# A change to a kernel

A Trainium2 kernel in raw Bass. Each change is traced through the code before it is run; then its result is given, and at the end why.

## The inputs

The reference program's inputs, by name, type and shape:

~~~text
x: float32 [32, 256, 256]
ctx_1024: float32 [32, 120, 256]
L0_attn_input_weights: float32 [256, 256]
L0_attn_xis: float32 [256]
L0_attn_proj_matrix: float32 [256, 256]
L0_xattn_Wq: float32 [256, 256]
L0_xattn_bq: float32 [256]
L0_xattn_Wk: float32 [256, 256]
L0_xattn_bk: float32 [256]
L0_xattn_Wv: float32 [256, 256]
L0_xattn_bv: float32 [256]
L0_xattn_Wo: float32 [256, 256]
L0_xattn_bo: float32 [256]
L0_ffn_cn_w1: float32 [256, 256]
L0_ffn_cn_b1: float32 [256]
L0_ffn_cn_w2: float32 [256, 128]
L0_ffn_cn_b2: float32 [128]
L0_ffn_cn_w3: float32 [128, 64]
L0_ffn_cn_b3: float32 [64]
L0_ffn_cn_w4: float32 [64, 1]
L0_ffn_cn_b4: float32 [1]
L0_ffn_gc_w1: float32 [256, 128]
L0_ffn_gc_b1: float32 [128]
L0_ffn_gc_w2: float32 [128, 64]
L0_ffn_gc_b2: float32 [64]
L0_ffn_gc_w3: float32 [64, 1]
L0_ffn_gc_b3: float32 [1]
L0_ffn_adaptive_range: float32 [1]
L1_attn_W_in: float32 [1024, 256]
L1_attn_conv_w: float32 [512, 1, 4]
L1_attn_conv_b: float32 [512]
L1_attn_A_log: float32 [512, 16]
L1_attn_D: float32 [512]
L1_attn_W_out: float32 [256, 512]
L1_ffn_router_w: float32 [256, 8]
L1_ffn_router_b: float32 [8]
L1_ffn_expert_w: float32 [8, 256, 256]
L1_ffn_expert_b: float32 [8, 256]
~~~

## The kernel

This version passes the check below. Parts that the changes do not touch are left out, as marked.

~~~python
from contextlib import ExitStack
import numpy as np
import concourse.bass as bass
from concourse import mybir
F32 = mybir.dt.float32
BF16 = mybir.dt.bfloat16
ALU = mybir.AluOpType
ACT = mybir.ActivationFunctionType
AX = mybir.AxisListType.X
P = 128
B, S, D = 32, 256, 256
KEYS = 120
HEADS, DK = 16, 16
NB = 2
G = B // NB
T = NB * S
NT = T // P
DC = D // P
HC = HEADS // DC
DV = DK + 1
INNER, STATES, TAPS = 512, 16, 4
IC = INNER // P
PAD = TAPS - 1
EXPERTS = 8
# ... lines 25 to 50 left out
for _name, _n in [("xis", DC), ("bq", DC), ("bk", DC), ("cn_b1", 2), ("cn_b2", 1), ("cn_b3", 1), ("cn_b4", 1),
# ... lines 52 to 63 left out
    "gc_w1": (P, DC * 128), "gc_w2": (P, 64), "gc_w3": (64, P),
    "winT": (P, DC * 2 * INNER), "woutT": (P, IC * D),
    "router_w": (P, DC * EXPERTS), "expert_w": (P, DC * EXPERTS * D), "expert_b": (EXPERTS, D),
    "columns": (P, N_COLUMNS), "rows": (P, N_ROWS), "ident": (P, P),
}
class Signal:
# ... lines 70 to 76 stand in the diff
    def start(self, eng, g):
        self.eng, self.g, self.n = eng, g, 0
    def then(self, ins):
        self.n += 1
        return ins.then_inc(self.sem, 1)
    def settle(self, behind=0):
        self.eng.wait_ge(self.sem, self.at(self.g, self.n - behind))
    def link(self, ins):
        self.then(ins)
        self.settle()
# ... lines 87 to 92 stand in the diff
        def sem(name, per=1, head=0):
            return Signal(ctx.enter_context(nc.semaphore(name)), per, head)
        def chain(name, per):
            return Chain(ctx.enter_context(nc.semaphore(name)), per)
        bank = [ctx.enter_context(nc.psum_tensor(f"bank{i}", [P, 512], F32)) for i in range(8)]
        W = {name: sb("w_" + name, list(shape)) for name, shape in WEIGHTS.items()}
        def col(name, k=0, rows=P):
            at = COLUMNS[name][0] + k
            return W["columns"][0:rows, at:at + 1]
# ... lines 102 to 117 left out
        half_b4 = sb("half_b4", [P, 1])
# ... lines 119 to 123 left out
        head_rows = sb("head_rows16", [2 * HEADS, HEADS, KEYS], BF16)
        ident16 = sb("ident16", [P, P], BF16)
        x0 = sb("x0", [P, NT, D])
        x0T = sb("x0T", [P, DC, T])
        ctxT = sb("ctxT", [P, DC, NB * KEYS])
# ... lines 129 to 134 left out
        vals = sb("vals", [KEYS, NB, HEADS, DV])
        qT = sb("qT", [P, DC, T])
        smax = sb("smax", [P, NT, HEADS])
        smax_hi = sb("smax_hi", [P, NT, 2, HEADS], BF16)
        smax_rest = sb("smax_rest", [P, NT, HEADS])
        smaxT = sb("smaxT", [2 * HEADS, T], BF16)
        probs = sb("probs", [KEYS, 4, 2, S])
        wsum = sb("wsum", [P, NT, HEADS])
        ctxn = feats[:, :, :].rearrange("p c (t h d) -> p (c t) h d", t=2, h=HEADS)
# ... lines 144 to 150 left out
        def in_spare(k, n, rows=P):
            return spare[0:rows, k * NB * S:(k + n) * NB * S]
        h1 = in_spare(0, 2).rearrange("p (b r s) -> p b r s", b=NB, r=2)
        h2 = in_spare(2, 1).rearrange("p (b s) -> p b s", b=NB)
        h3 = in_spare(3, 1, 64).rearrange("p (b s) -> p b s", b=NB)
        gate = in_spare(4, 1).rearrange("p (b s) -> p b s", b=NB)
        couple = in_spare(5, 1).rearrange("p (b s) -> p b s", b=NB)
        turn = sq[:, :, :].rearrange("p c (b s) -> p c b s", b=NB)
        xpad = sb("xpad", [P, IC, NB, PAD + S])
# ... lines 160 to 164 left out
        a_ring = sb("a_ring", [P, RING, NB, S])
        state = sb("state", [P, 3, T])
        ysum = sb("ysum", [P, 2, T])
        yT = xpad[:, :, :, PAD:PAD + S]
        ctxTb = sb("ctxTb", [P, DC, NB * KEYS])
        ctxb = sb("ctxb", [KEYS, NB, D])
# ... lines 171 to 184 left out
        class Norm:
            def __init__(self, name, x, xT):
# ... lines 187 to 191 left out
                self.xT = xT
# ... lines 193 to 198 left out
                if xT is not None:
# ... lines 200 to 204 left out
        n1, n2, n3 = Norm("ln1", x12, x12T), Norm("ln2", x12, x12T), Norm("ln3", x3, x3T)
        n4, n5, n6 = Norm("ln4", x45, x45T), Norm("ln5", x45, x45T), Norm("ln6", x6, None)
        x1b, acc = x12, x6
        loaded_w = sem("loaded_w")
        loaded_x = sem("loaded_x", 3 * 16)
        loaded_ctx = sem("loaded_ctx", 2 * 16)
        stored = sem("stored", 16, 1)
# ... lines 212 to 234 left out
        logits_ready = sem("logits_ready", NB * HEADS // 2)
        probs_ready = sem("probs_ready", NB * HEADS // 2)
        pv_ready = sem("pv_ready", NB * HEADS // 2)
# ... lines 238 to 246 left out
        CYC = 3 * NB
        l1_psum = sem("l1_psum", CYC)
        l1_ready = sem("l1_ready", 2 * CYC)
        l2_psum = sem("l2_psum", CYC)
        l2_ready = sem("l2_ready", CYC)
        l3_psum = sem("l3_psum", CYC)
        l3_ready = sem("l3_ready", CYC)
        l4_psum = sem("l4_psum", CYC)
        gate_ready = sem("gate_ready", CYC)
        cyc_chain = chain("cyc_chain", 3 * CYC)
        z_ready = sem("z_ready", 2 * CYC, 1)
# ... lines 258 to 265 left out
        delta_ready = sem("delta_ready", IC)
        STEPS = IC * STATES
        decay_ready = sem("decay_ready", STEPS)
        scanned = chain("scanned", len(PLAN))
# ... lines 270 to 281 left out
        MOE = NT * EXPERTS // 2
        expert_ready = sem("expert_ready", MOE)
        acc_start = sem("acc_start", 2)
        expert_added = sem("expert_added", 2 * MOE, 1)
# ... lines 286 to 301 left out
        def norm_rstd(a, n, g):
            a.wait_ge(n.var_ready.sem, n.var_ready.at(g, 1))
            a.activation(n.logv[:, :], n.mv[:, :, 1], ACT.Ln, bias=eps[:, :]).then_inc(n.log_ready.sem, 1)
            a.wait_ge(n.log_ready.sem, n.log_ready.at(g, 1))
            a.activation(n.rstd[:, :], n.logv[:, :], ACT.Exp, scale=-0.5).then_inc(n.rstd_ready.sem, 1)
# ... lines 307 to 311 left out
        def norm_turn(pe, n, g, banks):
            for c in range(DC):
                for t in range(NT):
                    pe.wait_ge(n.x_ready.sem, n.x_ready.at(g, t + 1))
                    last = pe.transpose(banks[c][:, t * P:(t + 1) * P], n.x[:, t, c * P:(c + 1) * P], ident[:, :])
                last.then_inc(n.turned.sem, 1)
        def norm_copy(a, n, g, banks):
            for c in range(DC):
                a.wait_ge(n.turned.sem, n.turned.at(g, c + 1))
                a.copy(n.xT[:, c, :], banks[c][:, :]).then_inc(n.xT_ready.sem, 1)
        def tiles(bank_, half=None):
            return bank_[:, :].rearrange("p (t d) -> p t d", t=2)
        OUT = [bank[2], bank[3]]
        TURN = [bank[4], bank[5]]
        MB = [bank[6], bank[7]]
        def added_after(s):
            return 4 * (s // 2) + 3 + s % 2
        block = ctx.enter_context(nc.Block())
        @block.sync
        def _(sp):
# ... lines 332 to 344 stand in the diff
                sp.wait_ge(v_psum.sem, v_psum.at(g, 1))
                sp.sem_inc(held.sem, 1)
                sp.wait_ge(kT_psum.sem, kT_psum.at(g, 1))
                sp.sem_inc(held.sem, 1)
            def back_free(g):
                sp.wait_ge(n5.sub_ready.sem, n5.sub_ready.at(g, 2))
                sp.sem_inc(held.sem, 1)
# ... lines 352 to 369 stand in the diff
            store(G - 1)
            sp.wait_ge(stored.sem, stored.at(G, 0))
        @block.tensor
        def _(pe):
            def mm(o, l, r, start, stop):
                return pe.matmul(o, l, r, start=start, stop=stop)
            def setup():
                pe.wait_ge(loaded_w.sem, 16 * (len(W) + 1))
                pe.wait_ge(const_v.sem, const_v.per)
                pe.wait_ge(const_p.sem, 3)
                for r in range(DC):
                    for c in range(DC):
                        mm(bank[r][:, 0:D], rf_scaled[:, c, r * P:(r + 1) * P], rfwT[:, c, :], c == 0, False)
                    mm(bank[r][:, 0:D], rf_norm[:, r * P:(r + 1) * P], rf_sqsum[:, :], False, True)\
                        .then_inc(const_t.sem, 1)
            def rfs(g):
                pe.wait_ge(loaded_x.sem, loaded_x.at(g, 48))
                pe.wait_ge(sqsum_ready.sem, sqsum_ready.at(g, 1))
                for r in range(DC):
                    for c in range(DC):
                        mm(bank[r][:, :], rf_scaled[:, c, r * P:(r + 1) * P], x0T[:, c, :], c == 0, False)
                    mm(bank[r][:, :], rf_norm[:, r * P:(r + 1) * P], sqsum[:, :], False, True)\
                        .then_inc(dots_ready.sem, 1)
            def project(g, n, ready, lhsT, rhs, k, banks, wait_each=None):
                if wait_each is None:
                    pe.wait_ge(ready.sem, ready.at(g, ready.per))
# ... lines 396 to 401 left out
            def key_values(g):
                pe.wait_ge(feats_ready.sem, feats_ready.at(g, DC))
                for e in range(DC):
                    for c in range(DC):
                        last = mm(bank[0][:, e * 240:(e + 1) * 240], wk[:, c, e * P:(e + 1) * P], ctxT[:, c, :],
                                  c == 0, c == DC - 1)
                last.then_inc(kT_psum.sem, 1)
                for b in range(NB):
                    for c in range(DC):
                        last = mm(bank[1][0:KEYS, b * D:(b + 1) * D], ctxT[:, c, b * KEYS:(b + 1) * KEYS],
                                  wv[:, c, :], c == 0, c == DC - 1)
                last.then_inc(v_psum.sem, 1)
            def queries(g):
                pe.wait_ge(n1.xT_ready.sem, n1.xT_ready.at(g, DC))
                pe.wait_ge(n1.sum_ready.sem, n1.sum_ready.at(g, 2))
                for e in range(DC):
                    for c in range(DC):
                        last = mm(bank[2 + e][:, :], wq[:, c, e * P:(e + 1) * P], n1.xT[:, c, :], c == 0, c == DC - 1)
                    last.then_inc(q_psum.sem, 1)
            def scores(g, s0, s1):
                pe.wait_ge(vals_ready.sem, vals_ready.at(g, NB))
                for s in range(s0, s1):
# ... lines 424 to 429 left out
                    for half in range(2):
                        last = mm(bank[2 * pair + half][:, 0:480], qT[:, e, t * P:(t + 1) * P],
                                  kmask[:, t // 2, e, 4 * half:4 * half + 4, :], True, True)
                    last.then_inc(scores_ready.sem, 1)
            def turn_maxima(g):
                pe.wait_ge(hi_ready.sem, hi_ready.at(g, 1))
                pe.wait_ge(n1.xT_ready.sem, n1.xT_ready.at(g, DC))
                smaxT_bank = bank[4][0:2 * HEADS, 0:T // 2].bitcast(BF16)
# ... lines 438 to 441 left out
            def weigh(g, s):
                b, pair = divmod(s, HEADS // 2)
# ... lines 444 to 447 left out
                for k in range(2):
                    h = 2 * pair + k
                    dst = bank[s % 4][0:KEYS, k * S:(k + 1) * S]
                    mm(dst, kmask[:, b, h // HC, h % HC, :], qT[:, h // HC, b * S:(b + 1) * S], True, False)
                    last = mm(dst, head_rows[:, h, :], smaxT[:, b * S:(b + 1) * S], False, True)
                last.then_inc(logits_ready.sem, 1)
            def mix(g, s):
                b, pair = divmod(s, HEADS // 2)
# ... lines 456 to 458 left out
                for q in range(2):
                    for k in range(2):
                        h = 2 * pair + k
                        last = mm(bank[4 + q][:, h * DV:(h + 1) * DV], probs[:, s % 4, k, q * P:(q + 1) * P],
                                  vals[:, b, h, :], True, True)
                last.then_inc(pv_ready.sem, 1)
            def attend(g, s0, s1):
                for s in range(s0, s1):
                    if s < NB * HEADS // 2:
                        weigh(g, s)
                    if s >= 2:
                        mix(g, s - 2)
            def output(g):
                pe.wait_ge(probs_ready.sem, probs_ready.at(g, NB * HEADS // 2))
                for c in range(DC):
                    for t in range(NT):
                        pe.wait_ge(ctxn_ready.sem, ctxn_ready.at(g, t + 1))
                        last = pe.transpose(bank[c][:, t * P:(t + 1) * P],
                                            ctxn[:, t, c * HC:(c + 1) * HC, :].rearrange("p h d -> p (h d)"),
                                            ident[:, :])
                    last.then_inc(ctxn_turned.sem, 1)
                project(g, n2, ctxnT_ready, ctxnT, wo, DC, OUT)
            def glob(g):
                z = bank[0]
                pe.wait_ge(zsum_ready.sem, zsum_ready.at(g, DC))
                for c in range(DC):
                    last = mm(z[:, 0:NB], gc_w1[:, c, :], zsum[:, c, :], c == 0, c == DC - 1)
                last.then_inc(glob_psum.sem, 1)
                pe.wait_ge(glob_ready.sem, glob_ready.at(g, 1))
# ... lines 488 to 499 stand in the diff
                        for c in range(DC):
# ... lines 501 to 521 stand in the diff
                for t in range(NT):
                    pe.wait_ge(z_ready.sem, z_ready.at(g, 2 * (CYC - NB) + 2 * (t // 2) + 2))
                    for c in range(DC):
                        last = pe.transpose(OUT[t // 2][:, t % 2 * D + c * P:t % 2 * D + (c + 1) * P],
                                            n2.xT[:, c, t * P:(t + 1) * P], ident[:, :])
                    if t % 2:
                        last.then_inc(n3.sub_ready.sem, 1)
            def mamba_in(g, b):
# ... lines 530 to 532 left out
                for j in range(2 * IC):
                    if j >= 2:
                        pe.wait_ge(in_read.sem, in_read.at(g, j - 1))
                    for c in range(DC):
                        last = mm(MB[j % 2][:, :], winT[:, c, j * P:(j + 1) * P], n3.xT[:, c, :], c == 0, c == DC - 1)
# ... lines 538 to 547 left out
            def gated_in(g):
                pe.wait_ge(n4.xT_ready.sem, n4.xT_ready.at(g, DC))
                pe.wait_ge(loaded_ctx.sem, loaded_ctx.at(g, 32))
                for b in range(NB):
                    for c in range(DC):
                        last = mm(MB[0][0:KEYS, b * S:(b + 1) * S], ctxTb[:, c, b * KEYS:(b + 1) * KEYS],
                                  n4.xT[:, c, b * S:(b + 1) * S], c == 0, c == DC - 1)
                last.then_inc(u_psum.sem, 1)
            def gated_out(g, m):
# ... lines 557 to 559 left out
                for t in range(NT):
                    last = mm(MB[t // 2][:, t % 2 * D:t % 2 * D + D], uu[:, t * P:(t + 1) * P],
                              ctxb[:, t // 2, :], True, True)
                    if t % 2:
                        last.then_inc(n5.sub_ready.sem, 1)
            def router(g):
                pe.wait_ge(n5.xT_ready.sem, n5.xT_ready.at(g, DC))
                for t in range(NT):
                    for c in range(DC):
                        last = mm(MB[0][:, t * EXPERTS:(t + 1) * EXPERTS], n5.xT[:, c, t * P:(t + 1) * P],
# ... lines 570 to 582 left out
            def experts(g, s0, s1):
                for s in range(s0, s1):
                    pair, t = s // NT, s % NT
                    if s >= 2:
                        pe.wait_ge(expert_added.sem, expert_added.at(g, added_after(s - 2)))
                    else:
                        pe.wait_ge(acc_start.sem, acc_start.at(g, 2))
                    for c in range(DC):
                        last = mm(MB[s % 2][:, :], n5.xT[:, c, t * P:(t + 1) * P],
                                  expert_w[:, c, pair * 2 * D:(pair + 1) * 2 * D], c == 0, c == DC - 1)
                    last.then_inc(expert_ready.sem, 1)
            def turn(f, m, b):
# ... lines 595 to 604 left out
                if b is not None:
                    norm_turn(pe, n5, b, MB)
                    router(b)
                if f is not None:
                    norm_turn(pe, n1, f, TURN)
                    queries(f)
                if b is not None:
                    expert_bias(b)
                for k in range(4):
                    if f is not None:
                        scores(f, 2 * k, 2 * k + 2)
                    if b is not None:
# ... lines 617 to 641 stand in the diff
                    mamba_out(m)
                    norm_turn(pe, n4, m, [bank[0], bank[1]])
                if f is not None:
                    norm_turn(pe, n3, f, TURN)
            setup()
            dots_ready.start_ahead(pe)
            pe.wait_ge(const_a.sem, 4)
# ... lines 649 to 655 stand in the diff
        def _(v):
            def setup():
                const_v.start(v, 0)
                for k in range(RING):
                    const_v.then(v.memset(a_ring[:, k, :, 0:1], 0.0))
                const_v.then(v.memset(xpad[:, :, :, 0:PAD], 0.0))
# ... lines 662 to 673 left out
                const_v.then(v.tensor_scalar(half_b4[:, :], col("cn_b4"), 0.5, None, ALU.mult))
                const_v.end()
                v.tensor_scalar(half_gb3[:, :], col("gc_b3"), 0.5, None, ALU.mult).then_inc(const_v2.sem, 1)
                v.tensor_scalar(gate_scale[:, :], col("range"), 0.3, col("sign"), ALU.mult, ALU.mult)\
                    .then_inc(const_v2.sem, 1)
                v.tensor_scalar(glob_scale[:, :], col("range"), 0.7, col("sign"), ALU.mult, ALU.mult)\
                    .then_inc(const_v2.sem, 1)
                v.tensor_scalar(base_sign[:, :], col("sign"), 0.1, None, ALU.mult).then_inc(const_v2.sem, 1)
# ... lines 682 to 684 left out
            def ln1_sum(g):
                v.wait_ge(loaded_x.sem, loaded_x.at(g, 48))
                norm_add(v, n1, g, [(tiles(OUT[h]), x0[:, 2 * h:2 * h + 2, :]) for h in range(2)])
                norm_stats(v, n1, g)
            def values(g):
                v.wait_ge(v_psum.sem, v_psum.at(g, 1))
                for b in range(NB):
                    v.tensor_tensor(out=vals[:, b, :, 0:DK],
                                    in0=bank[1][0:KEYS, b * D:(b + 1) * D].rearrange("p (h d) -> p h d", h=HEADS),
                                    in1=row("bv")[0:KEYS, :].rearrange("p (h d) -> p h d", h=HEADS),
                                    op=ALU.add).then_inc(vals_ready.sem, 1)
            def maxima(g, s0, s1):
                for s in range(s0, s1):
                    t, e = divmod(s, DC)
                    v.wait_ge(scores_ready.sem, scores_ready.at(g, s + 1))
                    for half in range(2):
                        h0 = e * HC + 4 * half
                        last = v.tensor_reduce(smax[:, t, h0:h0 + 4],
                                               bank[2 * (s % 2) + half][:, 0:480].rearrange("p (h k) -> p h k", h=4),
# ... lines 704 to 713 left out
            def copy_maxima(g):
                v.wait_ge(smaxT_psum.sem, smaxT_psum.at(g, 1))
                v.tensor_copy(smaxT[:, :], bank[4][0:2 * HEADS, 0:T // 2].bitcast(BF16)).then_inc(smaxT_ready.sem, 1)
            def normalize_context(g, b):
                v.wait_ge(pv_ready.sem, pv_ready.at(g, (b + 1) * HEADS // 2))
                for q in range(2):
                    t = 2 * b + q
                    o = bank[4 + q][:, 0:HEADS * DV].rearrange("p (h d) -> p h d", h=HEADS)
                    att_chain.then(v.reciprocal(wsum[:, t, :], o[:, :, DK]))
                for q in range(2):
                    t = 2 * b + q
                    o = bank[4 + q][:, 0:HEADS * DV].rearrange("p (h d) -> p h d", h=HEADS)
                    v.wait_ge(att_chain.sem, att_chain.at(g, t + 1))
                    v.tensor_tensor(out=ctxn[:, t, :, :], in0=o[:, :, 0:DK],
                                    in1=wsum[:, t, :].unsqueeze(2).to_broadcast([P, HEADS, DK]),
                                    op=ALU.mult).then_inc(ctxn_ready.sem, 1)
            def ln2_sum(g):
                v.wait_ge(x1b_ready.sem, x1b_ready.at(g, 1))
                norm_add(v, n2, g, [(tiles(OUT[h]), x1b[:, 2 * h:2 * h + 2, :]) for h in range(2)])
                norm_stats(v, n2, g)
            def sequence_sums(g):
                for c in range(DC):
                    v.wait_ge(n2.xT_ready.sem, n2.xT_ready.at(g, c + 1))
                    v.tensor_reduce(zsum[:, c, :], n2.xT[:, c, :].rearrange("p (b s) -> p b s", b=NB), AX, ALU.add)\
# ... lines 738 to 743 left out
            def rotate(g, s):
                b = s % NB
                z0 = n2.xT[:, 0, b * S:(b + 1) * S]
                z1 = n2.xT[:, 1, b * S:(b + 1) * S]
                if s == 0:
                    v.wait_ge(base_ready.sem, base_ready.at(g, 1))
                v.wait_ge(gate_ready.sem, gate_ready.at(g, s + 1))
                cyc_chain.link(v.tensor_scalar(couple[:, b, :], gate[:, b, :], gate_scale[:, :], base[:, b:b + 1],
                                               ALU.mult, ALU.add))
                cyc_chain.then(v.tensor_tensor(out=turn[:, 0, b, :], in0=couple[:, b, :], in1=z1, op=ALU.mult))
                cyc_chain.link(v.tensor_tensor(out=turn[:, 1, b, :], in0=couple[:, b, :], in1=z0, op=ALU.mult))
                v.tensor_tensor(out=z0, in0=z0, in1=turn[:, 0, b, :], op=ALU.add).then_inc(z_ready.sem, 1)
                v.tensor_tensor(out=z1, in0=z1, in1=turn[:, 1, b, :], op=ALU.subtract).then_inc(z_ready.sem, 1)
                if s == CYC - 1:
                    cyc_chain.end()
            def ln3_sum(g):
                norm_add(v, n3, g, [(tiles(OUT[h]), n2.x[:, 2 * h:2 * h + 2, :]) for h in range(2)])
                norm_stats(v, n3, g)
            def convolve(g):
                conv_chain.start(v, g)
                for c0 in range(0, IC, 2):
                    v.wait_ge(in_read.sem, in_read.at(g, c0 + 2))
                    for k in range(TAPS):
                        for c in range(c0, c0 + 2):
                            o = conv[:, c, :].rearrange("p (b s) -> p b s", b=NB)
                            x = xpad[:, c, :, k:k + S]
                            w = col("conv_w", c * TAPS + k)
# ... lines 771 to 784 left out
            def step(g, what, c, n):
# ... lines 786 to 798 left out
                elif what == "mul":
                    scanned.then(v.tensor_tensor(out=total, in0=total, in1=res[:, c, :], op=ALU.mult))
                elif what == "out":
                    scanned.then(v.scalar_tensor_tensor(
                        out=yT[:, c, :, :], in0=total.rearrange("p (b s) -> p b s", b=NB), scalar=col("D", c),
                        in1=xc[:, c, :].rearrange("p (b s) -> p b s", b=NB), op0=ALU.add, op1=ALU.mult))
            def states(g, upto):
                if g is None:
                    return
                if scanned.n is None:
                    scanned.start(v, g)
                while scanned.n < upto:
                    step(g, *PLAN[scanned.n])
                if upto == len(PLAN):
                    scanned.end()
                    scanned.n = None
# ... lines 815 to 821 left out
            def ln5_sum(g):
                norm_add(v, n5, g, [(tiles(MB[h]), n4.x[:, 2 * h:2 * h + 2, :]) for h in range(2)])
                norm_stats(v, n5, g)
# ... lines 825 to 856 left out
            def start_sum(g):
                v.wait_ge(stored.sem, stored.at(g, 0))
# ... lines 859 to 863 left out
            def combine(g, s0, s1):
                for s2 in range(s0 // 2, s1 // 2):
                    pair, t0 = s2 // 2, s2 % 2 * 2
                    for e in range(2):
                        for t in (t0, t0 + 1):
                            s = pair * NT + t
                            done = 4 * s2 + 2 * e + (t - t0)
                            if e == 0:
                                v.wait_ge(expert_ready.sem, expert_ready.at(g, s + 1))
                            if e:
                                v.wait_ge(expert_added.sem, expert_added.at(g, done - 1))
                            elif pair:
                                v.wait_ge(expert_added.sem, expert_added.at(g, done - 5))
                            x = 2 * pair + e
                            v.scalar_tensor_tensor(out=acc[:, t, :], in0=MB[s % 2][:, e * D:(e + 1) * D],
                                                   scalar=weight[:, t, x:x + 1], in1=acc[:, t, :], op0=ALU.mult,
                                                   op1=ALU.add).then_inc(expert_added.sem, 1)
            def ln6_stats(g):
                n = n6
                n.chain.start(v, g)
                v.wait_ge(expert_added.sem, expert_added.at(g, 2 * MOE))
# ... lines 885 to 892 left out
            def ln6_apply(g):
                n = n6
                v.wait_ge(n.rstd_ready.sem, n.rstd_ready.at(g, 1))
                for t in range(NT):
                    v.tensor_scalar(n.x[:, t, :], acc[:, t, :], n.mv[:, t, 0:1], n.rstd[:, t:t + 1],
                                    ALU.subtract, ALU.mult).then_inc(n.x_ready.sem, 1)
            def turn_(f, m, b):
# ... lines 900 to 908 stand in the diff
                    norm_apply(v, n5, b)
                if f is not None:
                    values(f)
                    norm_apply(v, n1, f)
                if b is not None:
                    route(b)
                states(m, 4)
                if b is not None:
                    pick_expert(b)
                states(m, 6)
                if b is not None:
                    start_sum(b)
                states(m, 8)
                for k in range(4):
                    if f is not None:
                        maxima(f, 2 * k, 2 * k + 2)
                    if b is not None and k % 2:
                        combine(b, 2 * (k // 2), 2 * (k // 2) + 2)
                if f is not None:
                    negate_maxima(f)
                states(m, 12)
# ... lines 930 to 964 stand in the diff
                    ln6_apply(b)
                if m is not None:
                    ln4_sum(m)
                if f is not None:
                    ln3_sum(f)
                if m is not None:
                    norm_apply(v, n4, m)
                if f is not None:
                    norm_apply(v, n3, f)
            scanned.n = None
            setup()
            expert_added.start_ahead(v)
            z_ready.start_ahead(v)
# ... lines 978 to 984 stand in the diff
        def _(a):
            def nat():
                a.preload_act_table_set("natural_log_exp_and_others")
            def setup():
                nat()
                a.wait_ge(loaded_w.sem, 16 * (len(W) + 1))
                at, n = COLUMNS["A_log"]
                a.activation(decay[:, :], W["columns"][:, at:at + n], ACT.Exp).then_inc(const_a.sem, 1)
                a.wait_ge(const_v.sem, const_v.per)
                a.wait_ge(const_v2.sem, 5)
                for r in range(DC):
                    a.wait_ge(const_t.sem, DC)
                    a.activation(rf_out[:, r, :], bank[r][:, 0:D], ACT.Exp, bias=rf_bias[:, r:r + 1])\
                        .then_inc(const_a.sem, 1)
                a.activation(g1[:, :], eps[:, :].to_broadcast([P, NB]), ACT.Copy).then_inc(const_a.sem, 1)
            def feat(g):
                for r in range(DC):
                    a.wait_ge(dots_ready.sem, dots_ready.at(g, r + 1))
                    a.activation(feats[:, r, :], bank[r][:, :], ACT.Exp, bias=rf_bias[:, r:r + 1])\
                        .then_inc(feats_ready.sem, 1)
            def keys(g):
                a.wait_ge(kT_psum.sem, kT_psum.at(g, 1))
                for e in range(DC):
                    a.activation(kT[:, e, :], bank[0][:, e * 240:(e + 1) * 240], ACT.Identity, bias=col("bk", e))\
                        .then_inc(kT_ready.sem, 1)
            def queries(g):
                for e in range(DC):
                    a.wait_ge(q_psum.sem, q_psum.at(g, e + 1))
                    a.activation(qT[:, e, :], bank[2 + e][:, :], ACT.Identity, bias=col("bq", e))\
                        .then_inc(qT_ready.sem, 1)
            def softmax(g, s0, s1):
                for s in range(s0, s1):
# ... lines 1017 to 1019 left out
                    a.activation(probs[:, s % 4, :, :].rearrange("p k s -> p (k s)"), bank[s % 4][0:KEYS, :],
                                 ACT.Exp, scale=1.0 / np.sqrt(DK)).then_inc(probs_ready.sem, 1)
            def copy_context(g):
                for c in range(DC):
                    a.wait_ge(ctxn_turned.sem, ctxn_turned.at(g, c + 1))
                    a.copy(ctxnT[:, c, :], bank[c][:, :]).then_inc(ctxnT_ready.sem, 1)
            def global_network(g):
                z = bank[0]
                a.wait_ge(glob_psum.sem, glob_psum.at(g, 1))
                a.activation(g1[:, :], z[:, 0:NB], ACT.Gelu, bias=col("gc_b1"), scale=1.0 / S)\
                    .then_inc(glob_ready.sem, 1)
                a.wait_ge(glob_psum.sem, glob_psum.at(g, 2))
                a.activation(g2[:, :], z[0:64, NB:2 * NB], ACT.Gelu, bias=col("gc_b2", 0, 64))\
                    .then_inc(glob_ready.sem, 1)
# ... lines 1034 to 1064 stand in the diff
                        a.preload_act_table_set("silu_and_others")
                    a.wait_ge(in_psum.sem, in_psum.at(g, j + 1))
                    src = MB[j % 2][:, :]
                    if j < IC:
                        a.copy(xpad[:, j, :, PAD:PAD + S], src.rearrange("p (b s) -> p b s", b=NB))\
                            .then_inc(in_read.sem, 1)
                    else:
                        a.activation(res[:, j - IC, :], src, ACT.Silu).then_inc(in_read.sem, 1)
                for c in range(IC):
                    a.wait_ge(conv_ready.sem, conv_ready.at(g, c + 1))
                    a.activation(xc[:, c, :], conv[:, c, :], ACT.Silu, bias=col("conv_b", c)).then_inc(xc_ready.sem, 1)
            def softplus(g):
                a.wait_ge(xc_ready.sem, xc_ready.at(g, IC))
                a.activation(soft[:, :, :], xc[:, :, :], ACT.Exp, scale=-1.0).then_inc(exp_ready.sem, 1)
                a.wait_ge(exp_ready.sem, exp_ready.at(g, 1))
                a.activation(soft[:, :, :], soft[:, :, :], ACT.Ln, bias=1.0).then_inc(soft_ready.sem, 1)
            decays_done = [0]
            def decays(g, upto):
                if g is None:
                    return
                for k in range(decays_done[0], upto):
                    c = k // STATES
                    if k % STATES == 0:
                        a.wait_ge(delta_ready.sem, delta_ready.at(g, c + 1))
                    if k >= RING:
                        a.wait_ge(scanned.sem, scanned.at(g, AFTER["scan", (k - RING) // STATES,
                                                                   (k - RING) % STATES]))
                    a.activation(a_ring[:, k % RING, :, 1:S],
                                 delta[:, c, :].rearrange("p (b s) -> p b s", b=NB)[:, :, 1:S],
                                 ACT.Exp, scale=decay[:, k:k + 1]).then_inc(decay_ready.sem, 1)
                    if k % STATES == 0:
                        a.activation(xc2[:, c % 2, :], xc[:, c, :], ACT.Square).then_inc(xc2_ready.sem, 1)
                decays_done[0] = upto % STEPS
# ... lines 1098 to 1107 left out
            def gelu():
                a.preload_act_table_set("gelu_and_others")
            def turn_(f, m, b):
# ... lines 1111 to 1114 left out
                nat()
# ... lines 1116 to 1126 left out
                if f is not None:
                    norm_copy(a, n1, f, TURN)
                    queries(f)
                decays(m, 4)
                if b is not None:
                    route(b)
                decays(m, 6)
                if b is not None:
# ... lines 1135 to 1163 stand in the diff
                if b is not None:
                    norm_rstd(a, n6, b)
                if m is not None:
                    norm_rstd(a, n4, m)
                if f is not None:
                    norm_rstd(a, n3, f)
                if m is not None:
                    norm_copy(a, n4, m, [bank[0], bank[1]])
                if f is not None:
                    norm_copy(a, n3, f, TURN)
            setup()
# ... lines 1175 to 1181 stand in the diff
        def _(p):
            def setup():
                p.wait_ge(loaded_w.sem, 16 * (len(W) + 1))
                for c in range(DC):
                    p.tensor_tensor(out=rf_sq[:, c, :], in0=rfwT[:, c, :], in1=rfwT[:, c, :], op=ALU.mult)\
                        .then_inc(const_p.sem, 1)
# ... lines 1188 to 1192 left out
            def norms(g):
                p.wait_ge(loaded_x.sem, loaded_x.at(g, 48))
                p.wait_ge(dots_ready.sem, dots_ready.at(g, 0))
                p.wait_ge(z_ready.sem, z_ready.at(g, 0))
                sq_chain.start(p, g)
                for c in range(DC):
                    sq_chain.then(p.tensor_tensor(out=sq[:, c, :], in0=x0T[:, c, :], in1=x0T[:, c, :], op=ALU.mult))
# ... lines 1200 to 1221 left out
            def turn_(f, m):
                if f is not None:
                    norms(f)
                if m is not None:
                    deltas(m)
                if f is not None:
                    mask_keys(f)
                    add_bias(f)
            setup()
# ... lines 1231 to 1237 stand in the diff
    w = {k: np.asarray(a) for k, a in w.items()}
    def rows_to_chunks(a):
        k = a.shape[0] // P
        return a.reshape(k, P, -1).transpose(1, 0, 2).reshape(P, -1)
    def as_columns(a, n):
        return a.reshape(n, -1).T if a.size > n else np.broadcast_to(a.reshape(1, n), (P, n))
    def padded(a):
        return np.concatenate([a.reshape(-1, 1), np.zeros((P - a.size, 1), a.dtype)])
    cols = {
        "xis": as_columns(w["L0_attn_xis"], DC), "bq": as_columns(w["L0_xattn_bq"], DC),
        "bk": as_columns(w["L0_xattn_bk"], DC), "cn_b1": as_columns(w["L0_ffn_cn_b1"], 2),
        "cn_b2": as_columns(w["L0_ffn_cn_b2"], 1), "cn_b3": padded(w["L0_ffn_cn_b3"]),
# ... lines 1250 to 1260 left out
    head_rows = np.tile(np.repeat(np.eye(HEADS, dtype=mybir.dt.np(BF16)), KEYS, axis=1), (2, 1)).reshape(2 * HEADS, HEADS, KEYS)
    arrays = {
# ... lines 1263 to 1277 left out
        "xT": x.reshape(G, T, DC, P).transpose(0, 3, 2, 1),
        "ctxT": c.reshape(G, NB * KEYS, DC, P).transpose(0, 3, 2, 1),
        "ctx": c.reshape(G, NB, KEYS, D).transpose(0, 2, 1, 3),
    }
    return {n: np.ascontiguousarray(a) for n, a in arrays.items()}
def kernel(**inputs):
# ... lines 1284 to 1292 left out
    return np.asarray(y).reshape(G, P, NT, D).transpose(0, 2, 1, 3).reshape(B, S, D)
~~~

## The check

Each version is built for the chip and then run in the instruction-level simulator with its race detector on. The run must end, and the outputs must be finite and agree with the reference within bounds. A version can fail by a data race, a semaphore race, a deadlock, NaN or inf, wrong values, a read of memory that it has not written, or a refusal by the build. The simulator fills memory that was never written with NaN and refuses most reads of bytes that still belong to an earlier tile. The race detector takes semaphore waits and drains, with what follows from them, as order. Queue order serves between TensorE's matmuls and transposes, except in the row-tile case below; on another engine it does not order a compute instruction's write after an earlier compute instruction's read, whatever the distance. It also counts as data races, when nothing orders them, two engines on one PSUM bank and 32-partition quadrant, reads included; two matmuls from different row tiles of one tiling mode into one bank and quadrant; and two Pool instructions in which different Q7 cores both read or both write the same 16 partitions, the cores being counted from each operand's start partition. A wait on an engine's compute instruction covers its earlier compute instructions. Most reads of SBUF or PSUM bytes last written under another tensor's name are refused, padding included.

## Change 1, to the kernel above

~~~diff
--- before.py
+++ after.py
@@ -70,7 +70,8 @@
     def __init__(self, sem, per, head=0):
         self.sem, self.per, self.head = sem, per, head
     def at(self, g, n):
-        return g * self.per + n + self.head
+        i, ahead = g if isinstance(g, tuple) else (0, g)
+        return i * self.per + (ahead * self.per + n + self.head)
     def start_ahead(self, eng):
         eng.sem_inc(self.sem, self.head)
 class Chain(Signal):
@@ -87,6 +88,7 @@
     def end(self):
         assert self.n == self.per, (self.n, self.per)
 def program(nc, ins, out):
+    nc.disable_value_cache = True
     with ExitStack() as ctx:
         def sb(name, shape, dt=F32):
             return ctx.enter_context(nc.sbuf_tensor(name, shape, dt))
@@ -332,13 +334,15 @@
             for name in W:
                 sp.dma_start(W[name][:, :], ins[name]).then_inc(loaded_w.sem, 16)
             sp.dma_start(head_rows[:, :, :], ins["head_rows"]).then_inc(loaded_w.sem, 16)
+            def at(tensor, g):
+                return tensor[g[0] + g[1]] if isinstance(g, tuple) else tensor[g]
             def load_front(g):
-                sp.dma_start(x0T[:, :, :], ins["xT"][g]).then_inc(loaded_x.sem, 16)
-                sp.dma_start(x0[:, :, :], ins["x"][g]).then_inc(loaded_x.sem, 16)
-                sp.dma_start(ctxT[:, :, :], ins["ctxT"][g]).then_inc(loaded_x.sem, 16)
+                sp.dma_start(x0T[:, :, :], at(ins["xT"], g)).then_inc(loaded_x.sem, 16)
+                sp.dma_start(x0[:, :, :], at(ins["x"], g)).then_inc(loaded_x.sem, 16)
+                sp.dma_start(ctxT[:, :, :], at(ins["ctxT"], g)).then_inc(loaded_x.sem, 16)
             def load_back(g):
-                sp.dma_start(ctxTb[:, :, :], ins["ctxT"][g]).then_inc(loaded_ctx.sem, 16)
-                sp.dma_start(ctxb[:, :, :], ins["ctx"][g]).then_inc(loaded_ctx.sem, 16)
+                sp.dma_start(ctxTb[:, :, :], at(ins["ctxT"], g)).then_inc(loaded_ctx.sem, 16)
+                sp.dma_start(ctxb[:, :, :], at(ins["ctx"], g)).then_inc(loaded_ctx.sem, 16)
             def front_free(g):
                 sp.wait_ge(n1.sum_ready.sem, n1.sum_ready.at(g, 2))
                 sp.sem_inc(held.sem, 1)
@@ -352,18 +356,18 @@
             def store(g):
                 sp.wait_ge(n6.x_ready.sem, n6.x_ready.at(g, NT))
                 sp.sem_inc(held.sem, 1)
-                sp.dma_start(out[g], n6.x[:, :, :]).then_inc(stored.sem, 16)
+                sp.dma_start(at(out, g), n6.x[:, :, :]).then_inc(stored.sem, 16)
             stored.start_ahead(sp)
             load_front(0)
             load_back(0)
             front_free(0)
             load_front(1)
             with sp.Fori(0, G - 2) as i:
-                front_free(i + 1)
-                load_front(i + 2)
-                back_free(i)
-                load_back(i + 1)
-                store(i)
+                front_free((i, 1))
+                load_front((i, 2))
+                back_free((i, 0))
+                load_back((i, 1))
+                store((i, 0))
             back_free(G - 2)
             load_back(G - 1)
             store(G - 2)
@@ -488,12 +492,12 @@
                 mm(z[0:64, NB:2 * NB], W["gc_w2"][:, :], g1[:, :], True, True).then_inc(glob_psum.sem, 1)
                 pe.wait_ge(glob_ready.sem, glob_ready.at(g, 2))
                 mm(z[:, 2 * NB:3 * NB], W["gc_w3"][:, :], g2[:, :], True, True).then_inc(glob_psum.sem, 1)
-            def cycle(g, k):
-                for b in range(NB):
-                    s = k * NB + b
-                    if k:
+            def layer(g, n, s):
+                b = s % NB
+                if n == 1:
+                    if s >= NB:
                         pe.wait_ge(z_ready.sem, z_ready.at(g, 2 * (s - NB) + 2))
-                    elif b == 0:
+                    elif s == 0:
                         pe.wait_ge(glob_ready.sem, glob_ready.at(g, 3))
                         pe.wait_ge(n2.xT_ready.sem, n2.xT_ready.at(g, DC))
                     for r in range(2):
@@ -501,21 +505,18 @@
                             last = mm(bank[b][:, r * S:(r + 1) * S], cn_w1[:, c, r * P:(r + 1) * P],
                                       n2.xT[:, c, b * S:(b + 1) * S], c == 0, c == DC - 1)
                     last.then_inc(l1_psum.sem, 1)
-                for b in range(NB):
-                    s = k * NB + b
+                elif n == 2:
                     pe.wait_ge(l1_ready.sem, l1_ready.at(g, 2 * s + 2))
-                    if k == 0:
+                    if s < NB:
                         pe.wait_ge(n2.sum_ready.sem, n2.sum_ready.at(g, 2))
                     for c in range(2):
                         last = mm(bank[2 + b][:, 0:S], cn_w2[:, c, :], h1[:, b, c, :], c == 0, c == 1)
                     last.then_inc(l2_psum.sem, 1)
-                for b in range(NB):
-                    s = k * NB + b
+                elif n == 3:
                     pe.wait_ge(l2_ready.sem, l2_ready.at(g, s + 1))
                     mm(bank[2 + b][0:64, S:2 * S], W["cn_w3"][:, :], h2[:, b, :], True, True)\
                         .then_inc(l3_psum.sem, 1)
-                for b in range(NB):
-                    s = k * NB + b
+                else:
                     pe.wait_ge(l3_ready.sem, l3_ready.at(g, s + 1))
                     mm(bank[4 + b][:, 0:S], W["cn_w4"][:, :], h3[:, b, :], True, True).then_inc(l4_psum.sem, 1)
             def rotate_back(g):
@@ -617,25 +618,30 @@
                         experts(b, k, k + 1)
                 if f is not None:
                     turn_maxima(f)
-                for k in range(6):
+                if f is not None:
+                    attend(f, 0, NB * HEADS // 2 + 2)
+                    output(f)
+                if b is not None:
+                    experts(b, 4, 8)
+                if f is not None:
+                    norm_turn(pe, n2, f, TURN)
+                if b is not None:
+                    experts(b, 8, 10)
+                if f is not None:
+                    glob(f)
+                for s in range(CYC):
                     if f is not None:
-                        attend(f, 3 * k, 3 * k + 3)
+                        layer(f, 1, s)
+                        if s:
+                            layer(f, 4, s - 1)
                     if b is not None:
-                        experts(b, 4 + k, 5 + k)
-                if f is not None:
-                    output(f)
-                if b is not None:
-                    experts(b, 10, 13)
-                if f is not None:
-                    norm_turn(pe, n2, f, TURN)
-                    glob(f)
-                    for k in range(3):
-                        cycle(f, k)
-                        if b is not None:
-                            experts(b, 13 + k, 14 + k)
+                        experts(b, 10 + s, 11 + s)
+                    if f is not None:
+                        layer(f, 2, s)
+                        layer(f, 3, s)
+                if f is not None:
+                    layer(f, 4, CYC - 1)
                     rotate_back(f)
-                elif b is not None:
-                    experts(b, 13, MOE)
                 if m is not None:
                     if b is not None:
                         pe.wait_ge(expert_added.sem, expert_added.at(b, 2 * MOE))
@@ -649,7 +655,7 @@
             turn(0, None, None)
             turn(1, 0, None)
             with pe.Fori(0, G - 2) as i:
-                turn(i + 2, i + 1, i)
+                turn((i, 2), (i, 1), (i, 0))
             turn(None, G - 1, G - 2)
             turn(None, None, G - 1)
         @block.vector
@@ -900,9 +906,10 @@
                 share = len(PLAN) // 4
                 if b is not None:
                     gated(b)
-                    ln5_sum(b)
                 if m is not None:
                     convolve(m)
+                if b is not None:
+                    ln5_sum(b)
                 if f is not None:
                     ln1_sum(f)
                 if b is not None:
@@ -930,35 +937,38 @@
                 if f is not None:
                     copy_maxima(f)
                 for k in range(6):
-                    states(m, 12 + 8 * (k + 1))
                     if f is not None and k == 3:
                         att_chain.start(v, f)
                         normalize_context(f, 0)
-                    if b is not None and k % 2:
-                        combine(b, 4 + 2 * (k // 2), 6 + 2 * (k // 2))
+                    states(m, 12 + 12 * (k + 1))
                 if f is not None:
                     normalize_context(f, 1)
                     att_chain.end()
-                states(m, 68)
+                states(m, 88)
                 if f is not None:
                     ln2_sum(f)
-                states(m, 72)
+                if b is not None:
+                    combine(b, 4, 6)
+                states(m, 92)
                 if f is not None:
                     norm_apply(v, n2, f)
-                states(m, 76)
-                if b is not None:
-                    combine(b, 10, 12)
+                if b is not None:
+                    combine(b, 6, 8)
+                states(m, 96)
                 if f is not None:
                     sequence_sums(f)
-                    states(m, 80)
+                if b is not None:
+                    combine(b, 8, 10)
+                states(m, 100)
+                if f is not None:
                     global_base(f)
-                    for s in range(CYC):
+                for s in range(CYC):
+                    if f is not None:
                         rotate(f, s)
-                        states(m, 80 + 8 * (s + 1))
-                        if b is not None and s == 1:
-                            combine(b, 12, 14)
-                if b is not None:
-                    combine(b, 12 if f is None else 14, MOE)
+                    if b is not None and s % 2:
+                        combine(b, 9 + s, 11 + s)
+                    states(m, (102, 104, 112, 116, 120, 124)[s])
+                if b is not None:
                     ln6_stats(b)
                 states(m, len(PLAN))
                 if b is not None:
@@ -978,7 +988,7 @@
             turn_(0, None, None)
             turn_(1, 0, None)
             with v.Fori(0, G - 2) as i:
-                turn_(i + 2, i + 1, i)
+                turn_((i, 2), (i, 1), (i, 0))
             turn_(None, G - 1, G - 2)
             turn_(None, None, G - 1)
         @block.scalar
@@ -1034,31 +1044,27 @@
                 a.wait_ge(glob_psum.sem, glob_psum.at(g, 3))
                 a.activation(gt[:, :], z[:, 2 * NB:3 * NB], ACT.Tanh, bias=half_gb3[:, :], scale=0.5)\
                     .then_inc(glob_ready.sem, 1)
-            def network(g, k):
-                if True:
-                    for b in range(NB):
-                        s = k * NB + b
-                        a.wait_ge(l1_psum.sem, l1_psum.at(g, s + 1))
-                        for r in range(2):
-                            a.activation(h1[:, b, r, :], bank[b][:, r * S:(r + 1) * S], ACT.Gelu,
-                                         bias=col("cn_b1", r)).then_inc(l1_ready.sem, 1)
-                    for b in range(NB):
-                        s = k * NB + b
-                        a.wait_ge(l2_psum.sem, l2_psum.at(g, s + 1))
-                        a.activation(h2[:, b, :], bank[2 + b][:, 0:S], ACT.Gelu, bias=col("cn_b2"))\
-                            .then_inc(l2_ready.sem, 1)
-                    for b in range(NB):
-                        s = k * NB + b
-                        a.wait_ge(l3_psum.sem, l3_psum.at(g, s + 1))
-                        a.activation(h3[:, b, :], bank[2 + b][0:64, S:2 * S], ACT.Gelu, bias=col("cn_b3", 0, 64))\
-                            .then_inc(l3_ready.sem, 1)
-                    for b in range(NB):
-                        s = k * NB + b
-                        a.wait_ge(l4_psum.sem, l4_psum.at(g, s + 1))
-                        if k:
-                            a.wait_ge(z_ready.sem, z_ready.at(g, 2 * (s - NB) + 2))
-                        a.activation(gate[:, b, :], bank[4 + b][:, 0:S], ACT.Tanh, bias=half_b4[:, :], scale=0.5)\
-                            .then_inc(gate_ready.sem, 1)
+            def network(g, n, s):
+                b = s % NB
+                if n == 1:
+                    a.wait_ge(l1_psum.sem, l1_psum.at(g, s + 1))
+                    for r in range(2):
+                        a.activation(h1[:, b, r, :], bank[b][:, r * S:(r + 1) * S], ACT.Gelu,
+                                     bias=col("cn_b1", r)).then_inc(l1_ready.sem, 1)
+                elif n == 2:
+                    a.wait_ge(l2_psum.sem, l2_psum.at(g, s + 1))
+                    a.activation(h2[:, b, :], bank[2 + b][:, 0:S], ACT.Gelu, bias=col("cn_b2"))\
+                        .then_inc(l2_ready.sem, 1)
+                elif n == 3:
+                    a.wait_ge(l3_psum.sem, l3_psum.at(g, s + 1))
+                    a.activation(h3[:, b, :], bank[2 + b][0:64, S:2 * S], ACT.Gelu, bias=col("cn_b3", 0, 64))\
+                        .then_inc(l3_ready.sem, 1)
+                else:
+                    a.wait_ge(l4_psum.sem, l4_psum.at(g, s + 1))
+                    if s >= NB:
+                        a.wait_ge(z_ready.sem, z_ready.at(g, 2 * (s - NB) + 2))
+                    a.activation(gate[:, b, :], bank[4 + b][:, 0:S], ACT.Tanh, bias=half_b4[:, :], scale=0.5)\
+                        .then_inc(gate_ready.sem, 1)
             def mamba_in(g):
                 for j in range(2 * IC):
                     if j == IC:
@@ -1135,29 +1141,30 @@
                     copy_weights(b)
                 decays(m, 8)
                 for k in range(8):
-                    decays(m, 8 + 3 * (k + 1))
+                    decays(m, 8 + 9 * (k + 1) // 2)
                     if f is not None:
                         softmax(f, 2 * k, 2 * k + 2)
-                decays(m, 36)
+                decays(m, 48)
                 if f is not None:
                     copy_context(f)
                     norm_rstd(a, n2, f)
-                decays(m, 44)
                 if f is not None:
                     norm_copy(a, n2, f, TURN)
+                decays(m, 56)
+                if f is not None:
                     gelu()
                     global_network(f)
-                    network(f, 0)
-                    if m is not None:
-                        nat()
-                        decays(m, 52)
-                        gelu()
-                    network(f, 1)
-                    if m is not None:
-                        nat()
-                        decays(m, 60)
-                        gelu()
-                    network(f, 2)
+                    for s in range(CYC):
+                        network(f, 1, s)
+                        if s:
+                            network(f, 4, s - 1)
+                        network(f, 2, s)
+                        network(f, 3, s)
+                        if s == 3 and m is not None:
+                            nat()
+                            decays(m, STEPS)
+                            gelu()
+                    network(f, 4, CYC - 1)
                     nat()
                 if m is not None:
                     decays(m, STEPS)
@@ -1175,7 +1182,7 @@
             turn_(0, None, None)
             turn_(1, 0, None)
             with a.Fori(0, G - 2) as i:
-                turn_(i + 2, i + 1, i)
+                turn_((i, 2), (i, 1), (i, 0))
             turn_(None, G - 1, G - 2)
             turn_(None, None, G - 1)
         @block.gpsimd
@@ -1231,7 +1238,7 @@
             turn_(0, None)
             turn_(1, 0)
             with p.Fori(0, G - 2) as i:
-                turn_(i + 2, i + 1)
+                turn_((i, 2), (i, 1))
             turn_(None, G - 1)
 def host_arrays(x, ctx_1024, **w):
     x, c = np.asarray(x), np.asarray(ctx_1024)
~~~

### Trace

1. Hunks in order.
- `Signal.at`: accepts `(i, ahead)`.
- `program`: `nc.disable_value_cache = True`.
- sync: tensor indexing through `at(tensor, g)`; tuples in the `Fori`.
- PE `cycle` becomes `layer(g, n, s)`: banks 0 to 5, signals l1 to l4.
- PE `turn`: attention runs whole; experts 4 to 15 move; layers run skewed by one.
- DVE: `convolve(m)` goes before `ln5_sum(b)`; `states` bounds and `combine` calls move.
- ACT: `network(g, n, s)`; `decays` bounds move; `decays(m, STEPS)` at s == 3.
- Tuples in the four engine loops.

2. `at`. For (i, 1) the value is `i*per + (per + n + head)`, the old `(i+1)*per + n + head`. At i = 0 and (0, 2) with per 12, n 4, head 1: 29 both ways. The DMA index `g[0] + g[1]` is the old one. Each tuple pair matches the old triple, and `is not None` holds for tuples. Printed uses of g go only through `at` or calls. Left-out lines cannot be checked.

3. Expert counts. MOE = 4*8/2 = 16. PE issues 0-3, 4-7, 8-9, then 10+s for s = 0..5, that is 10-15. DVE combines 0-2, 2-4, then 4-6, 6-8, 8-10, and at s = 1, 3, 5 calls `combine(b, 9 + s, 11 + s)`: 10-12, 12-14, 14-16. Sixteen on both sides.

4. Can experts block the front? Expert 6 waits for `added_after(4)` = 11, so `combine(4, 6)`, which follows `ln2_sum(f)`. That sum needs the output projection, issued before experts 4 to 8. Experts 8 and 9 stand after `norm_turn(n2)` and need 15 and 16 from `combine(6, 8)`, which follows `norm_apply(n2)`; the turn needs only the apply. `combine(8, 10)` follows `sequence_sums`, and experts 8 and 9 precede `glob`. Experts 10 and 11 need 19 and 20, reached before `global_base`. No cycle.

5. Experts inside the layer loop. Expert 12 at s = 2 needs 23, from `combine(10, 12)` after `rotate(1)`. `rotate(1)` needs gate 2, from `layer(4, 1)`, which PE issues in trip 2 before expert 12; ACT does `network(4, 1)` after `network(1, 2)`. `layer(1, 2)` waits z_ready 2 from `rotate(0)`, whose gate came in trip 1. Expert 14 at s = 4 needs 27, after `rotate(3)`, whose layer 4 is earlier in that PE trip. `combine(14, 16)` follows `rotate(5)`, fed by `layer(f, 4, CYC - 1)`, after expert 15. Closed.

6. Do the skewed layers overwrite live data? Bank b at s: the l1 write waits `2*(s-2)+2` of z_ready, behind `network(4, s-2)` and so behind the ACT read of l1. Bank 2+b: layer 2 waits l1_ready 2s+2, an ACT instruction after `network(3, s-2)`. Layer 3 waits l2_ready, so it never meets the read of columns 0:S. Bank 4+b: layer 4 waits l3_ready s+1, later on ACT than `network(4, s-2)`. All are ordered by bank, as the Trainium skill's PSUM page asks.

7. SBUF side. h1[b] is rewritten after l1_psum s+1, and PE issued `layer(2, s-2)` before that; the check lets a wait cover earlier instructions. h3[b] is rewritten after l3_psum of s; `layer(4, s-2)` was issued in trip s-1. gate[b] is guarded by `a.wait_ge(z_ready.sem, z_ready.at(g, 2 * (s - NB) + 2))`. `turn` and `couple`: `rotate(s)` waits gate s+1, itself behind z_ready of s-2, so the same-engine write after read is ordered.

8. End of the loop. `rotate_back` writes banks 2 and 3 after z_ready 10 and 12; `layer(4, 5)` already waited l3_ready 6, covering the last reads of bank 3. Banks 4 and 5 for n3 follow z_ready 12. Banks 0 and 1 for n4 follow too.

9. `convolve` ahead of `ln5_sum`. Convolve needs `in_read`, from ACT `mamba_in`, fed by PE `mamba_in` on MB. If PE ran `gated_out` first and held mamba for n5's sum, this would hang. `gated_out(g, m)` takes m, which fits a wait for mamba's reads of MB, making n5's sum the later one. ACT's n5 rstd uses Ln and Exp, which fits a place after `nat()`, while `mamba_in` loads the silu set. Deciding lines (530-532, 557-559, 595-604, 1111-1114 and 1116-1126 among them) are left out; the printed signatures favour closure.

10. Scan ring against decays. ACT's decay k waits for scan k - RING. Bounds before `softmax` 2k: 12, 17, 21, 26, 30, 35, 39, 44. DVE reaches plan 48 before `normalize_context(f, 0)`; at about two plan entries per scan that is 24 scans, within 26 decays. Plan 84 is about 42 scans, within 44, and ACT gets there without the second normalisation. `decays(48)` precedes `copy_context`; DVE has reached 88, about 42 scans, enough for RING of 6 or more. `decays(56)` precedes `global_network`; plan 100 gives about 48 scans, asking RING of 8.

11. The tightest place is `if s == 3 and m is not None:` with `decays(m, STEPS)`. ACT then still owes `network(4, 3)`, so DVE has passed only `rotate(2)` and `states(m, 112)`. Decay 63 needs scan 63 - RING. With 34 entries a channel, 112 holds 102 + 10, or 53 scans, which needs RING of 11; with 33 entries (the first scan straight into the sum) and scans one ahead, as three `state` slots allow, 99 + 13 holds 56 scans, which suits RING of 8. The old code asks about 6 to 8 (`decays(44)` against plan 76). RING and PLAN are left out, so this stays open; the jump from 104 to 112 at that trip fits filling this gap.

12. The other direction: DVE plan 116 after `rotate(3)` comes when ACT has passed the s == 3 block, so all 64 decays are issued. Plans 102, 104 and 112 need at most 56 decays by either count. Closed. The table switches around s == 3 return to gelu before the next `network`.

13. Weighing. Layers, banks, experts and semaphore counts close on printed lines. The riskiest new order is the ring wait in the s == 3 decays, fed by `states(m, (102, 104, 112, ...)[s])`; next is the moved `convolve`. A failure would most likely be a hang. The forecast is that it passes, with that doubt kept.

Verdict before the run: it passes the check (chance of passing: 66 in 100).

### Result

The version failed with a data race.

~~~text
RaceCondition: Single-core race (core 0)
WRITE(a_ring) without proper synchronization with prior op READ(a_ring) which is DVE instruction #339, but this WRITE is only synchronized with DVE instructions through #337.
Prior Instruction I-3196 : DVE TensorScalarPtr wait:S[decay_ready]>=57 out=[dt.float32@state_set+1024:[[1536, 128], [1, 512]]] in=[dt.float32@a_ring_set:[[4096, 128], [1, 512]], 0, dt.float32@xc2_set+512:[[1024, 128], [1, 512]]] op0=AluOpType.mult reverse0=False op1=AluOpType.add reverse1=False apply_transpose=False is_tensor_scalar_addr=False is_scalar_tensor_tensor=True is_tensor_tensor_scan=True negate_second_output=False  update:S[scanned]++1
Current Instruction I-6182 : ACT Activation wait:S[delta_ready]>=1 out=[dt.float32@a_ring_set+1:[[4096, 128], [256, 2], [1, 255]]] in=[dt.float32@soft_set+1:[[2048, 128], [256, 2], [1, 255]], 0, dt.float32@decay_set:[[64, 128], [1, 1]], 0] func=ActivationFunctionType.Exp  update:S[decay_ready]++1
~~~

## Trying a fix

The message sets an ACT write of `a_ring` slot 0, waiting `delta_ready` >= 1, against DVE #339, the scan that waits `decay_ready` >= 57. The order reached covers DVE only through #337. The DVE read is state 56 of group 0, slot 0 of a ring of 8 (4096/512). The ACT write is k = 0 of the same group, issued again. In `turn_(1, 0, None)` the new `decays(m, STEPS)` at s == 3 issues through 63, and `decays_done[0] = upto % STEPS` becomes 0. The trailing `decays(m, STEPS)` then emits all 64 again, the first eight without a `scanned` wait. The s == 3 call set this off. A repair must issue each decay once: the trailing call belongs only where f is None. This keeps the new early issue. The printed `states` calls reach `len(PLAN)` once.

~~~diff
--- before.py
+++ after.py
@@ -1167,5 +1167,5 @@
                     network(f, 4, CYC - 1)
                     nat()
-                if m is not None:
+                elif m is not None:
                     decays(m, STEPS)
                 if b is not None:
~~~

With f present, the s == 3 call completes the 64 decays and leaves the counter at 0 for the next turn. With f None, the count stands at 56 and the trailing call adds the last eight. So `decay_ready` rises by 64 per group. The first run reached this point of turn 1, so the ring wait at s == 3 closes there. The loop with all three groups, the first place where `convolve` stands ahead of `ln5_sum`, was not yet reached; a fault there is the remaining risk. Chance of passing: 85 in 100.

The patched version passed the check.

The run confirms that the trailing call was the fault and that the loop with all three groups, with `convolve` moved, passes in the simulator; the patched version was not run on a chip. The patch cures the fault: `elif m is not None:` adds no wait and gives up no part of the change. Ending the set with the trailing call instead, from a lower bound at s == 3, would also issue each decay once; it was not run, and the bounds it would need rest on `PLAN`, which is left out. No hunk was tested alone.

## Why change 1 failed

The deciding rule is the code's own counter: `decays_done[0] = upto % STEPS` makes the full bound mean both finished and not begun. Before the change, a turn with f and m stopped at `decays(m, 60)`, so the trailing call issued only 60 to 63. A chip is exposed too: the Trainium skill's overview calls unsynchronised concurrent access a real hazard. Also, `decay_ready` would gain 128 instead of 64 in each such turn, so later scans could start early (not run).

The trace in hindsight. Steps 10 to 12 took `decays` as reaching STEPS once. Step 12 wrote "all 64 decays are issued" and moved on; no step visited the kept `if m is not None:` with `decays(m, STEPS)` after `network(f, 4, CYC - 1)`, a context line of the same hunk. Step 13's claim that the semaphore counts close on printed lines is therefore false for `decay_ready`, declared with STEPS per group, and its guess that a failure would most likely be a hang missed the data race.

Step 11's open case of RING 11 falls: the message gives RING 8. The patched version keeps the s == 3 call and the moved `convolve` of step 9 and passes, so neither is a fault in the simulator. The bounds of step 10 (12, 17, 21, 26, 30, 35, 39, 44) and the expert counts of steps 3 to 5 recount correctly.

To carry over. When a change moves the final call of a helper that keeps its progress modulo its total, replay the counter through every later call in each branch of the turn: the full bound resets it, and a second full call repeats everything.
